# A change to a kernel

A Trainium2 kernel in raw Bass. Each change is traced through the code before it is run; then its result is given, and at the end why.

## The inputs

From the reference program:

~~~python
kernel_name = 'mk_adaln_d1_jaxref_r8_361d2b'
_drawn_inputs = setup_inputs
def setup_inputs(seed: int=0):
    np.random.seed(seed)
    _w = jnp.asarray
    def _L0_attn_setup():
        import jax, jax.numpy as jnp
        import numpy as np
        import math
        B, T, E = (2, 256, 256)
        G, QPG, D = (4, 4, 128)
        def sinusoidal_pe(t, d, dtype):
            pos = jnp.arange(t, dtype=jnp.float32)[:, None]
            i = jnp.arange(0, d, 2, dtype=jnp.float32)
            inv_freq = jnp.exp(-(jnp.log(10000.0) * i / d))
            ang = pos * inv_freq
            pe = jnp.zeros((t, d), dtype=jnp.float32)
            pe = pe.at[:, 0::2].set(jnp.sin(ang)).at[:, 1::2].set(jnp.cos(ang))
            return pe.astype(dtype)
        key = jax.random.key(seed)
        ks = jax.random.split(key, 6)
        s = lambda fan_in: 1.0 / math.sqrt(fan_in)
        return {'x': jax.random.normal(ks[0], (B, T, E), dtype=jnp.float32), 'wq': jax.random.uniform(ks[1], (E, G * QPG * D), jnp.float32, -s(E), s(E)), 'bq': jax.random.uniform(ks[2], (G * QPG * D,), jnp.float32, -s(E), s(E)), 'wkv': jax.random.uniform(ks[3], (E, 2 * G * D), jnp.float32, -s(E), s(E)), 'bkv': jax.random.uniform(ks[4], (2 * G * D,), jnp.float32, -s(E), s(E)), 'wo': jax.random.uniform(ks[5], (G * QPG * D, E), jnp.float32, -s(G * QPG * D), s(G * QPG * D))}
    _L0_attn_in = _L0_attn_setup()
    def _L0_ffn_setup():
        import jax, jax.numpy as jnp
        import numpy as np
        NUM_EXPERTS_PER_TOK = 2
        key = jax.random.key(seed)
        k1, k2, k3, k4 = jax.random.split(key, 4)
        B, S, D, O, E = (4, 256, 256, 256, 8)
        x = jax.random.normal(k1, (B, S, D), dtype=jnp.float32)
        gate_w = jax.random.normal(k2, (E, D), dtype=jnp.float32) * (1.0 / np.sqrt(D))
        expert_w = jax.random.normal(k3, (E, O, D), dtype=jnp.float32) * (1.0 / np.sqrt(D))
        expert_b = jax.random.normal(k4, (E, O), dtype=jnp.float32) * 0.01
        return {'x': x, 'gate_w': gate_w, 'expert_w': expert_w, 'expert_b': expert_b}
    _L0_ffn_in = _L0_ffn_setup()
    _L0_c = _w((lambda *s: np.random.randn(*s).astype(np.float32) * 0.05)(2, 256))
    _L0_wmod = _w((lambda *s: np.random.randn(*s).astype(np.float32) * 0.05)(256, 6 * 256) * 256 ** (-0.5))
    _d = {'L0_attn_x': _L0_attn_in['x'], 'L0_attn_wq': _L0_attn_in['wq'], 'L0_attn_bq': _L0_attn_in['bq'], 'L0_attn_wkv': _L0_attn_in['wkv'], 'L0_attn_bkv': _L0_attn_in['bkv'], 'L0_attn_wo': _L0_attn_in['wo'], 'L0_ffn_gate_w': _L0_ffn_in['gate_w'], 'L0_ffn_expert_w': _L0_ffn_in['expert_w'], 'L0_ffn_expert_b': _L0_ffn_in['expert_b'], 'L0_c': _L0_c, 'L0_wmod': _L0_wmod}
    _x0 = _d['L0_attn_x']
    _d['L0_attn_x'] = jax.random.normal(jax.random.fold_in(jax.random.key(seed), 1), (2, 1024, 256), dtype=_x0.dtype)
    del _x0
    return _d
def setup_inputs(seed=0):
    import zlib
    import numpy as np
    out = dict(_drawn_inputs(seed))
    spreads = {}
    factors = {'L0_attn_wq': 6.173,
     'L0_attn_bq': 8.0,
     'L0_attn_wkv': 3.393,
     'L0_attn_bkv': 5.693,
     'L0_attn_wo': 3.031,
     'L0_ffn_expert_b': 38.134}
    for name, (base, spread) in spreads.items():
        noise = np.random.default_rng([zlib.crc32(name.encode()), seed]).standard_normal(out[name].shape)
        drawn = base * np.exp(spread * noise) if base else spread * noise
        out[name] = jnp.asarray(drawn.astype(out[name].dtype))
    for name, factor in factors.items():
        out[name] = (out[name] * factor).astype(out[name].dtype)
    return out
~~~

## The kernel

This version passes the check below. Parts that the changes do not touch are left out, as marked.

~~~python
from contextlib import ExitStack
import numpy as np
import concourse.bass as bass
from concourse import mybir
F32 = mybir.dt.float32
F32R = mybir.dt.float32r
BF16 = mybir.dt.bfloat16
U32 = mybir.dt.uint32
ALU = mybir.AluOpType
ACT = mybir.ActivationFunctionType
AXIS_X = mybir.AxisListType.X
P = 128
B, T, E = 2, 1024, 256
G, QPG, D = 4, 4, 128
HEADS = G * QPG
KE = E // P
NT = T // P
CH = 512
NC = T // CH
TPC = CH // P
EXPERTS, O = 8, 256
# ... lines 22 to 30 left out
HALF = NT // 2
SLOTS = FREE * NT + EXPERTS - 1
SLOTS1 = FREE * HALF + EXPERTS - 1
ALL_SLOTS = SLOTS + SLOTS1
# ... lines 35 to 37 left out
LATER_MIXES = EXPERTS - 2
# ... lines 39 to 74 left out
ROWS = ["ga1", "ga0", "gb0", "sb0", "cb0", "sb1", "cb1", "gb1"]
# ... lines 76 to 101 left out
def adaln_block(nc, x, wq, bq, wkv, bkv, wo, gate_w, expert_w, expert_b, c_in, wmod, out):
    ctx = ExitStack()
    with ctx:
        def sem(name):
            return ctx.enter_context(nc.semaphore(name))
# ... lines 107 to 126 left out
        acc = sb("acc", [P, B * NT, E])
# ... lines 128 to 165 left out
        xs = acc
# ... lines 167 to 187 left out
        earlier = at("earlier", [P, P], F32, side_at)
# ... lines 189 to 195 left out
        row_of = {"ga1": gate_row1[:, :], "ga0": mod_rows0[:, 0, :], "gb0": mod_rows0[:, 1, :],
                  "sb0": mod_rows0[:, 2, :], "cb0": mod_rows0[:, 3, :],
                  "gb1": mod_rows1[:, 0, :], "sb1": mod_rows1[:, 1, :], "cb1": mod_rows1[:, 2, :]}
        spread_of = {"ga1": spread_g[:, :, :], "ga0": spread_a, "gb0": spread_b,
                     "sb0": spread_g[:, :, :], "cb0": spread0[:, :, :], "sb1": spread1[:, 0:KE, :],
                     "cb1": spread1[:, KE:2 * KE, :], "gb1": spread1[:, 2 * KE:3 * KE, :]}
        column_of = {"ga1": (MOD_GA, 1), "ga0": (MOD_GA, 0), "gb0": (MOD_GB, 0), "sb0": (MOD_SB, 0), "cb0": (MOD_CB, 0),
                     "sb1": (MOD_SB, 1), "cb1": (MOD_CB, 1), "gb1": (MOD_GB, 1)}
# ... lines 204 to 244 left out
        we_hi = at("we_hi", [P, KE, EXPERTS, O], F32R, kv_at)
        we_lo = at("we_lo", [P, KE, EXPERTS, O], F32R, kv_at + 16384)
# ... lines 247 to 249 left out
        bias_raw = at("bias_raw", [FREE, EXPERTS * O], F32, h_at)
        y_slot = at("y_slot", [P, SLOT_OUT, O], F32, h_at)
# ... lines 252 to 260 left out
        bias_planes = moe("bias_planes", [P, EXPERTS, O], F32R)
        slot_hi = [moe(f"slot_hi{i}", [P, KE, P], F32R) for i in range(SLOT_PLANES)]
        slot_lo = [moe(f"slot_lo{i}", [P, KE, P], F32R) for i in range(SLOT_PLANES)]
        bias_ones = moe("bias_ones", [P, P], F32R)
# ... lines 265 to 300 left out
        coef = tight("coef", [P, HALF, EXPERTS])
# ... lines 302 to 305 left out
        h2_hi = [moe(f"h2_hi{i}", [P, KE, P], F32R) for i in range(2)]
        h2_lo = [moe(f"h2_lo{i}", [P, KE, P], F32R) for i in range(2)]
        y_even = moe("y_even", [P, 2, O])
        y_odd = moe("y_odd", [P, 2, O])
        y_sum = at("y_sum", [P, HALF, O], F32, pt_at)
        slot_dram = nc.dram_tensor("slot_rows_dram", [SLOTS * P, E], F32, kind="Internal").ap()
        y_dram = nc.dram_tensor("slot_out_dram", [SLOTS * P, O], F32, kind="Internal").ap()
        slot_dram1 = nc.dram_tensor("slot_rows_dram1", [SLOTS1 * P, E], F32, kind="Internal").ap()
        y_dram1 = nc.dram_tensor("slot_out_dram1", [SLOTS1 * P, O], F32, kind="Internal").ap()
        ps_s = ctx.enter_context(nc.psum_tensor("ps_s", [P, 2, T], F32))
        ps_t = ctx.enter_context(nc.psum_tensor("ps_t", [P, 2, CH], F32))
        ps_o = ctx.enter_context(nc.psum_tensor("ps_o", [P, CH], F32))
# ... lines 318 to 326 left out
        def slot_bank(s):
            return kv_bank(s % 2) if s < SLOTS else (ps_o, ps_m)[s % 2]
        def turn_bank(u):
            return ps_o if u % 2 == 0 else kv_bank(2)
        def gate_bank(u):
            return kv_bank(3) if u < HALF else ps_m
        def late_bank(d, e2):
            return kv_bank((e2 + 2) % 4)
# ... lines 335 to 366 left out
        slot_t, slot_hi_set, slot_lo_set, slot_mm, slot_out = (
            sem("slot_t"), sem("slot_hi_set"), sem("slot_lo_set"), sem("slot_mm"), sem("slot_out"))
# ... lines 369 to 380 left out
        xn2_set, h2_hi_set, h2_lo_set = (
            sem("xn2_set"), sem("h2_hi_set"), sem("h2_lo_set"))
        coef_step, coef_set, first_mixed = sem("coef_step"), sem("coef_set"), sem("first_mixed")
        moe_mm, mixed = sem("moe_mm"), sem("mixed")
        ysum_set, yout_set, out_done = sem("ysum_set"), sem("yout_set"), sem("out_done")
# ... lines 386 to 397 left out
        def _(sp):
            sp.dma_start(c_rows[:, :], c_in).then_inc(c_in_set, 16)
            for c in range(NC):
                tiles = slice(c * TPC, (c + 1) * TPC)
# ... lines 402 to 410 left out
            for b in range(1, B):
                tiles = slice(b * NT, (b + 1) * NT)
# ... lines 413 to 422 left out
            for b in range(B):
# ... lines 424 to 428 left out
                if b == 0:
# ... lines 430 to 433 left out
                    sp.dma_start(acc[:, NT:2 * NT, :], x_tiles[:, NT:2 * NT, :]).then_inc(x1_sum_in, 16)
# ... lines 435 to 452 left out
            for i, (lo, hi) in enumerate(((0, 4), (4, 12), (12, HELD_SLOTS))):
                sp.dma_start(slot_rows[:, lo:hi, :], slot_v[:, lo:hi, :]).then_inc(slots_in[i], 16)
            sp.dma_start(slot_rows_more[:, :, :], slot_v[:, HELD_SLOTS:SLOTS, :]).then_inc(slots_in[3], 16)
            for s in range(SLOTS):
                sp.wait_ge(slot_out, s + 1)
# ... lines 458 to 460 left out
            for i, lo in enumerate(NEAR_PIECES):
# ... lines 462 to 464 left out
                sp.dma_start(slot_rows1[:, lo:hi, :], slot1_v[:, lo:hi, :]).then_inc(slots_in[i % 4], 16)
# ... lines 466 to 468 left out
            def store_mixed(d):
                sp.wait_ge(yout_set, d + 1)
                sp.dma_start(out_tiles[:, NT + HALF + d, :], y_sum[:, d, :]).then_inc(out_done, 16)
            def store_slot(s):
                sp.wait_ge(slot_out, SLOTS + s + 1)
# ... lines 474 to 492 left out
        def _(pool):
# ... lines 494 to 504 left out
            def inverse_deviations(lo, hi, count):
                pool.wait_ge(var_set, count)
                pool.tensor_tensor(rstd[:, lo:hi], var_eps[:, lo:hi], neg_half[:, lo:hi],
# ... lines 508 to 510 left out
            def cut_wkv(b, parts):
                for i in parts:
                    hi, lo = ((wk_hi, wk_lo), (wv_hi, wv_lo))[i]
                    for k in range(KE):
                        pool.wait_ge(wkv_hi_set, 4 * b + 2 * i + k + 1)
                        pool.tensor_tensor(lo[:, k, :, :], wkv_raw[:, k, :, i, :], hi[:, k, :, :].bitcast(F32),
                                           ALU.subtract).then_inc(wkv_lo_set, 1)
            def clear_sums(b):
                pool.wait_ge(ht_mm[b], NC * KE)
                pool.memset(acc[:, b * NT:(b + 1) * NT, :], 0.0).then_inc(acc_zero, 1)
            def keys_lo(units):
                for u in units:
                    c, g = divmod(u, G)
                    part = slice(c * CH, (c + 1) * CH)
# ... lines 525 to 536 left out
            def second_hidden_lo():
                for u in range(NC * KE):
                    c, k = divmod(u, KE)
                    part = slice(c * CH, (c + 1) * CH)
# ... lines 541 to 543 left out
            def cut_wq(n, par):
# ... lines 545 to 548 left out
                pool.tensor_scalar(wq_hi[par][:, :, :], wq_raw[:, :, :], 1.0, 1.0, ALU.mult,
                                   ALU.mult).then_inc(wq_hi_set, 1)
# ... lines 551 to 553 left out
            def cut_wo(n, par, b):
                pool.wait_ge(wo_in, (n + 1) * 16)
                if b == 1:
                    if n == HEADS:
                        pool.wait_ge(side_set, side_count("rows", ROWS.index("ga1")))
                    pool.tensor_tensor(wo_raw[:, :], wo_raw[:, :], gate_row1[:, :], ALU.mult).then_inc(wo_scaled, 1)
# ... lines 560 to 563 left out
                pool.tensor_scalar(wo_hi[par][:, :], wo_raw[:, :], 1.0, 1.0, ALU.mult,
                                   ALU.mult).then_inc(wo_hi_set, 1)
# ... lines 566 to 568 left out
            def queries_lo(n, par, c):
                part = slice(c * CH, (c + 1) * CH)
# ... lines 571 to 573 left out
            def spread_columns(names):
                for name in names:
                    v, b = column_of[name]
                    for k in range(KE):
                        pool.tensor_scalar(spread_of[name][:, k, :], ident[:, :], 0.0, modt[:, v, k, b:b + 1],
                                           ALU.mult, ALU.add).then_inc(spread_set, 1)
# ... lines 580 to 597 left out
            def bias_tables():
                flat = bias_planes[0:FREE, :, :].rearrange("p x o -> p (x o)")
# ... lines 600 to 602 left out
                pool.memset(bias_ones[:, :].bitcast(F32), -1.0).then_inc(bias_set, 1)
                pool.memset(bias_planes[:, :, :].bitcast(F32), 0.0).then_inc(bias_step, 1)
                pool.wait_ge(bias_step, 2)
                pool.wait_ge(bias_in, 16 * FREE)
                pool.tensor_scalar(flat, bias_raw[:, :], 1.0, 1.0, ALU.mult, ALU.mult).then_inc(bias_step, 1)
                pool.wait_ge(bias_step, 3)
                pool.tensor_scalar(flat, flat.bitcast(F32), bias_sign[:, 0:1], 1.0, ALU.mult,
                                   ALU.mult).then_inc(bias_step, 1)
# ... lines 611 to 615 left out
            def near_row(m):
# ... lines 617 to 620 left out
                pool.tensor_tensor(row, row, row_of["cb1"], ALU.mult).then_inc(row1_step, 1)
                pool.wait_ge(row1_step, m + 1)
                pool.tensor_tensor(row, row, row_of["sb1"], ALU.add).then_inc(row1_set, 1)
            def late_row(d):
                m = HALF + d
                pool.wait_ge(rs2_set, m + 1)
                pool.tensor_scalar(xn2[:, d, :], acc[:, NT + m, :], mv2[:, m, 0:1], rs2[:, m:m + 1],
                                   ALU.subtract, ALU.mult).then_inc(xn2_set, 1)
            def first_residual(i):
# ... lines 630 to 633 left out
                pool.tensor_tensor(acc[:, i, :], acc[:, i, :], mod_rows0[:, 0, :], ALU.mult).then_inc(xga_set, 1)
                pool.wait_ge(xga_set, i + 1)
                pool.tensor_tensor(acc[:, i, :], acc[:, i, :], x_rows[:, i, :], ALU.add).then_inc(x1_set, 1)
            def hidden_row(i):
# ... lines 638 to 642 left out
                pool.tensor_scalar(row, acc[:, i, :], r_mv[:, i, 0:1], rstd[:, i:i + 1],
                                   ALU.subtract, ALU.mult).then_inc(rows_step, 1)
                pool.wait_ge(rows_step, 3 * i + 2)
                pool.tensor_tensor(row, row, mod_rows0[:, 3, :], ALU.mult).then_inc(rows_step, 1)
                pool.wait_ge(rows_step, 3 * i + 3)
                pool.tensor_tensor(row, row, mod_rows0[:, 2, :], ALU.add).then_inc(row_set, 1)
# ... lines 649 to 657 left out
            def frame(n, l, b):
# ... lines 659 to 678 left out
                if b == 1 and l + 2 == HEADS:
                    pool.wait_ge(q_mm, NC * B * HEADS)
                    pool.wait_ge(wo_cut, B * HEADS)
                    spread_columns(("sb1", "cb1", "gb1"))
# ... lines 683 to 724 left out
            def gather(j):
# ... lines 726 to 728 left out
                if j == NT:
                    for i in range(SLOT_OUT):
                        pool.wait_ge(y_stored[i], 16 * len(range(i, ALL_SLOTS, SLOT_OUT)))
# ... lines 732 to 757 left out
        def _(pe):
# ... lines 759 to 769 left out
            def held_late(out_ap, a, b, start, stop, a_lo_at=None):
                nc.tensor.matmul(out_ap, a[0], b[0], start=start, stop=False)
                nc.tensor.matmul(out_ap, a[0], b[1], start=False, stop=False)
                if a_lo_at:
                    pe.wait_ge(*a_lo_at)
                return nc.tensor.matmul(out_ap, a[1], b[0], start=False, stop=stop)
# ... lines 776 to 782 left out
            for _ in range(WARM_TURNS):
                pe.transpose(ps_o[:, 0:P], ident[:, :], ident[:, :])
            def modulate(pair):
                pe.wait_ge(wmod_in[pair], 32 if pair == 2 else 16)
                for i, m in enumerate(MOD_PAIRS[pair]):
                    for et in range(KE):
                        at_col = (i * KE + et) * B
                        for k in range(KE):
                            last = pe.matmul((kv_bank(2), ps_m, ps_o)[pair][:, at_col:at_col + B],
# ... lines 792 to 824 left out
            pe.transpose(ps_o[:, 0:nb], bias_rows[:, :], ident[0:nb, 0:nb])
            for k in range(KE):
                last = pe.transpose(ps_o[:, 64 + EXPERTS * k:64 + EXPERTS * (k + 1)],
                                    gate_rows[:, k * P:(k + 1) * P], ident[0:EXPERTS, 0:EXPERTS])
            last.then_inc(rows_t, 1)
            def queries(n, par, b, c, bank=ps_m):
                pe.wait_ge(wq_cut, n + 1)
                tokens = slice(c * CH, (c + 1) * CH)
                for k in range(KE):
                    last = moving_late(bank[:, :], (wq_hi[par][:, k, :], wq_lo[par][:, k, :]),
                                       (h_hi[b][:, k, tokens], h_lo[b][:, k, tokens]), k == 0, k == KE - 1)
                last.then_inc(q_mm, 1)
            def score_piece(n, par, g, q, first, at_start=False):
# ... lines 838 to 845 left out
                rows = slice(i * P, (i + 1) * P)
                col = score_offset(i) + c0
                keys = slice(c0, c0 + w)
                if whole:
                    last = nc.tensor.matmul(ps_s[:, 0, 0:P], raw[:, 0, 0:P], k_whole[:, g, :], start=True, stop=True)
                else:
                    last = held_late(ps_s[:, i % 2, col:col + w], (q_hi[par][:, rows], q_lo[par][:, rows]),
# ... lines 853 to 870 left out
            def weigh_values(n, g, q, first):
# ... lines 872 to 874 left out
                if q in LAST_STEP:
                    pe.wait_ge(pt_hi_set, n * NS + (q + 1))
                    last = nc.tensor.matmul(ps_o[:, CH - P:CH], v_whole[:, c, g, :], pt_whole[:, :],
                                            start=False, stop=True)
                else:
                    pe.wait_ge(pt_hi_set, n * NS + (q + 1))
                    lo = (max(j, c * TPC) - c * TPC) * P
                    last = moving_late(ps_o[:, lo:CH], (v_hi[:, j, g, :], v_lo[:, j, g, :]),
                                       (pt_hi[:, q % PT, lo:CH], pt_lo[:, q % PT, lo:CH]), j == 0, False,
                                       (pt_lo_set, n * CUTS + cuts_before(q + 1)))
                last.then_inc(pv_mm, 1)
            def project(n, par, c, pair):
                if pair == 0:
# ... lines 888 to 890 left out
                for i in range(2):
                    rows = slice((2 * pair + i) * P, (2 * pair + i + 1) * P)
                    last = held_late(ps_m[:, i * E:(i + 1) * E], (o_hi[c][:, rows], o_lo[c][:, rows]),
                                     (wo_hi[par][:, :], wo_lo[par][:, :]), True, True,
                                     (o_lo_set, n * NC + (c + 1)) if pair == 0 and i == 0 else None)
                last.then_inc(y_mm, 1)
            def turn_weights(u):
                e2, k = divmod(u, KE)
# ... lines 899 to 903 left out
                for i in range(2):
                    for h in range(KE):
                        col = (i * KE + h) * P
                        last = pe.transpose(kv_bank(2 + u % 2)[:, col:col + P],
                                            we_raw[:, 2 * e2 + i, h, k * P:(k + 1) * P], ident[:, :])
# ... lines 909 to 1004 left out
            def keys(b, u):
# ... lines 1006 to 1010 left out
                tokens = slice(c * CH, (c + 1) * CH)
# ... lines 1012 to 1020 left out
            def values(b, j):
# ... lines 1022 to 1031 left out
                for k in range(KE):
                    w = [t[:, k, :, :].rearrange("p g d -> p (g d)") for t in (wv_hi, wv_lo)]
                    last = held_late(ps_t[:, j % 2, :], (h_hi[b][:, k, s:s + P], h_lo[b][:, k, s:s + P]), w,
                                     k == 0, k == KE - 1)
                last.then_inc(kv_mm, 1)
            for b in range(B):
# ... lines 1038 to 1058 left out
                queries(n0, 0, b, 1, ps_o)
# ... lines 1060 to 1086 left out
            def slot_product(s, e):
# ... lines 1088 to 1092 left out
                elif s >= 2:
                    pe.wait_ge(slot_out, s - 1)
                pe.wait_ge(slot_hi_set, s + 1)
                bank = slot_bank(s)[:, 0:O]
                i = s % SLOT_PLANES
                nc.tensor.matmul(bank, bias_ones[:, :], bias_planes[:, bass.ds(e, 1), :].rearrange("p x o -> p (x o)"),
                                 start=True, stop=False)
                for k in range(KE):
                    w = [t[:, k, bass.ds(e, 1), :].rearrange("p x o -> p (x o)") for t in (we_hi, we_lo)]
                    last = held_late(bank, (slot_hi[i][:, k, :], slot_lo[i][:, k, :]), w,
# ... lines 1103 to 1108 left out
                    pe.wait_ge(late_read, HALF)
                elif u >= 2:
                    pe.wait_ge(late_read, u - 1)
                if u < HALF:
                    pe.wait_ge(row1_set, u + 1)
                    src = x_rows1[:, u, :]
                else:
                    pe.wait_ge(xn2_set, u - HALF + 1)
                    src = xn2[:, u - HALF, :]
                for k in range(KE):
                    last = pe.transpose(turn_bank(u)[:, k * P:(k + 1) * P], src[:, k * P:(k + 1) * P], ident[:, :])
                last.then_inc(late_turn, 1)
            def gate(u):
                pe.wait_ge(late_read, u + 1)
                if u == HALF:
                    pe.wait_ge(y_add, 4 * B * HEADS)
                for k in range(KE):
                    src = row_t1[:, u % 2, k, :] if u < HALF else h2[:, u - HALF, k, :]
                    last = pe.matmul(gate_bank(u)[:, (u % HALF) * EXPERTS:(u % HALF + 1) * EXPERTS], src, gate_t[:, k, :],
                                     start=k == 0, stop=k == KE - 1)
                last.then_inc(gate_mm, 1)
            def rank_again():
                pe.wait_ge(near["logits_set"], 1)
                pe.wait_ge(n_count_set, 1)
                pe.wait_ge(tables_set, 8)
                pe.matmul(kv_bank(3)[:, 0:(HALF + 1) * EXPERTS], every1[:, :], n_before[:, :, :].rearrange("p n e -> p (n e)"),
                          start=True, stop=False)
                pe.matmul(kv_bank(3)[:, 0:HALF * EXPERTS], earlier1[:, :], n_both[:, :, :].rearrange("p n e -> p (n e)"),
                          start=False, stop=True).then_inc(rank_mm, 1)
            def experts(d, e2):
                if e2 == 0:
                    pe.wait_ge(h2_hi_set, d + 1)
                if d == 0:
                    if e2 == 1:
                        pe.wait_ge(rank_set, 1)
                    if e2 == 2:
# ... lines 1145 to 1159 stand in the diff
            turn_after = {2: 0, 3: 1, 5: 2, 7: 3, 11: 4, 13: 5, 15: 6, 17: 7}
            gate_after = {4: 0, 5: 1, 7: 2, 9: 3, 15: 4, 17: 5, 19: 6, 20: 7}
            for s in range(SLOTS):
                if s + 2 < SLOTS:
                    turn_slot(s + 2)
                slot_product(s, first_e[s])
                if s in (1, 3):
                    pe.wait_ge(y_add, n * 4 + 2 + s // 2)
                    project(n, 1, 1, s // 2)
                if s in gate_after:
                    gate(gate_after[s])
                if s in turn_after:
                    late_step(turn_after[s])
                if s == 13:
                    rank_again()
            for d in range(HALF):
                for e2 in range(EXPERTS // 2):
                    if d == 1 and e2 == DENSE_EARLY:
                        for s in range(SLOTS, ALL_SLOTS):
                            if s + 2 < ALL_SLOTS:
                                turn_slot(s + 2)
                            slot_product(s, near_e[s - SLOTS])
                    experts(d, e2)
                    if d == 0 and e2 == 1:
                        pe.wait_ge(n_place_set, 1)
                        near_e.extend(chosen(n_expert_u, SLOTS1))
                    if d == 1 and e2 in (DENSE_EARLY - 2, DENSE_EARLY - 1):
                        turn_slot(SLOTS + e2 - (DENSE_EARLY - 2))
        @block.scalar
        def _(act):
            def keep_hi(dst, src, scale=1.0):
                return nc.scalar.activation(dst, src, ACT.Copy, scale=scale)
            act.wait_ge(rows_used, 1)
            nc.scalar.activation(sig_tmp[:, 0, :], silu_c[:, :, :].rearrange("p k b -> p (k b)"), ACT.Exp,
                                 scale=-1.0).then_inc(sig_exp, 1)
            act.dma_start(bias_rows[0:HEADS, :], bq.rearrange("(h d) -> h d", d=D)).then_inc(small_in, 16)
            act.dma_start(bias_rows[HEADS:HEADS + G, :], bkv_v[0, :, :]).then_inc(small_in, 16)
# ... lines 1197 to 1231 left out
            def probs_hi(n, q, first):
# ... lines 1233 to 1236 left out
                lo = (max(j, c * TPC) - c * TPC) * P
                dst = pt_whole[:, :] if q in LAST_STEP else pt_hi[:, q % PT, lo:CH]
                keep_hi(dst, ps_t[:, q % 2, lo:CH]).then_inc(pt_hi_set, 1)
            def output_hi(n, c, first):
# ... lines 1241 to 1243 left out
                keep_hi(o_hi[c][:, :], ps_o[:, :]).then_inc(o_hi_set, 1)
# ... lines 1245 to 1312 left out
            def side_read(b, l, q):
# ... lines 1314 to 1317 left out
                if kind == "rows":
                    dst, width = row_of[ROWS[i]], E
# ... lines 1320 to 1332 left out
            def slot_finish(s):
# ... lines 1334 to 1336 left out
                nc.scalar.activation(y_slot[:, s % SLOT_OUT, :], slot_bank(s)[:, 0:O], ACT.Copy).then_inc(slot_out, 1)
# ... lines 1338 to 1343 left out
            def hidden2_hi(d):
                act.wait_ge(late_read, HALF + d + 1)
                if d >= 2:
                    act.wait_ge(moe_mm, (d - 1) * 4)
                keep_hi(h2_hi[d % 2][:, :, :], h2[:, d, :, :]).then_inc(h2_hi_set, 1)
# ... lines 1349 to 1359 left out
            def mix_first(d):
# ... lines 1361 to 1363 left out
                if d >= 2:
                    act.wait_ge(ysum_set, 2 * (d - 2) + 1)
                act.wait_ge(moe_mm, d * 4 + 1)
                for e, y in ((0, y_even), (1, y_odd)):
                    nc.scalar.activation(y[:, par, :], late_bank(d, 0)[:, e * O:(e + 1) * O], ACT.Identity,
                                         scale=coef[:, d, e:e + 1]).then_inc(first_mixed, 1)
# ... lines 1370 to 1373 left out
            def weights_hi(u):
                e2, k = divmod(u, KE)
                act.wait_ge(we_t, u + 1)
                keep_hi(we_hi[:, k, 2 * e2:2 * e2 + 2, :].rearrange("p x o -> p (x o)"),
# ... lines 1378 to 1434 left out
            for s in range(SLOTS, ALL_SLOTS):
                if s + 2 < ALL_SLOTS:
# ... lines 1437 to 1442 left out
                if s + 2 == ALL_SLOTS:
                    weigh(SLOT_JOINS)
            weigh(SLOT_JOINS + 1)
            slot_finish(ALL_SLOTS - 1)
# ... lines 1447 to 1454 left out
        def _(dve):
# ... lines 1456 to 1459 left out
            nc.vector.tensor_scalar(sig_tmp[:, 1, :], sig_tmp[:, 0, :], 1.0, None, ALU.add).then_inc(dve_step, 1)
# ... lines 1461 to 1463 left out
            nc.vector.tensor_tensor(flat_c, flat_c, sig_tmp[:, 2, :], ALU.mult).then_inc(silu_set, 1)
            def row_stats(b, lo, hi):
                for i in range(lo, hi):
                    nc.vector.bn_stats(stats[:, i, :], xs[:, b * NT + i, :]).then_inc(ln_step, 1)
            def deviations(b, lo, hi):
                for i in range(lo, hi):
# ... lines 1470 to 1472 left out
                nc.vector.tensor_scalar(var_eps[:, lo:hi], mv[:, lo:hi, 1], EPS, None, ALU.add).then_inc(var_set, 1)
            def modulation_columns(pair):
                dve.wait_ge(modt_mm, pair + 1)
                for i in range(2):
                    cols = slice(i * KE * B, (i + 1) * KE * B)
                    last = nc.vector.tensor_scalar(modt[:, 2 * pair + i, :, :].rearrange("p k b -> p (k b)"),
                                                   (kv_bank(2), ps_m)[pair][:, cols], float(i), None, ALU.add)
                last.then_inc(modt_set, 1)
            def gate_columns():
                dve.wait_ge(modt_mm, 3)
                g = ps_o[:, 0:2 * KE * B]
                nc.vector.tensor_scalar(g_sign[:, :], g, 0.0, 2.0, ALU.is_ge, ALU.mult).then_inc(dve_step, 1)
                nc.vector.tensor_scalar(g_size[:, :], g, -1.0, 0.25, ALU.mult, ALU.max).then_inc(dve_step, 1)
# ... lines 1486 to 1488 left out
                nc.vector.scalar_tensor_tensor(modt[:, MOD_GA:MOD_GB + 1, :, :].rearrange("p m k b -> p (m k b)"),
                                               g_sign[:, :], -1.0, g_size[:, :], ALU.add, ALU.mult).then_inc(modt_set, 1)
            def normalise_first(c):
                dve.wait_ge(rstd_set, c + 1)
                for i in range(c * TPC, (c + 1) * TPC):
                    nc.vector.tensor_scalar(xs[:, i, :], xs[:, i, :], mv[:, i, 0:1], rstd[:, i:i + 1],
                                            ALU.subtract, ALU.mult).then_inc(xn_set, 1)
# ... lines 1496 to 1503 left out
            def first_hidden_lo(u):
                c, k = divmod(u, KE)
                part = slice(c * CH, (c + 1) * CH)
# ... lines 1507 to 1516 left out
            nc.vector.tensor_copy(qk_bias[:, :], ps_o[:, 0:HEADS + G])
            nc.vector.tensor_copy(gate_t[:, :, :].rearrange("p k e -> p (k e)"),
                                  ps_o[:, 64:64 + KE * EXPERTS]).then_inc(rows_set, 1)
            def kv_raw_part(b, u):
# ... lines 1521 to 1534 left out
                if u < G * NC:
                    c, g = divmod(u, G)
                    last = nc.vector.scalar_tensor_tensor(raw_of(b, u), kv_bank(u),
                                                          qk_bias[:, HEADS + g:HEADS + g + 1],
                                                          pos[:, c * CH:(c + 1) * CH], ALU.add, ALU.add)
                else:
                    last = nc.vector.tensor_tensor(raw_of(b, u), ps_t[:, u % 2, :], v_bias[:, :], ALU.add)
                last.then_inc(kv_raw, 1)
            def second_shift():
                dve.wait_ge(rstd_set, NC + 1)
                nc.vector.scalar_tensor_tensor(var_eps[:, :], mv[:, :, 0], -1.0, rstd[:, :], ALU.mult,
                                               ALU.mult).then_inc(shift_set, 1)
            def keys_lo(b, u):
                c, g = divmod(u, G)
                part = slice(c * CH, (c + 1) * CH)
# ... lines 1550 to 1552 left out
                nc.vector.scalar_tensor_tensor(k_lo[:, g, part], raw_of(b, u), SCALE, k_hi[:, g, part].bitcast(F32),
                                               ALU.mult, ALU.subtract).then_inc(k_cut, 1)
            def mask_tile(n, i):
# ... lines 1556 to 1558 left out
                nc.vector.tensor_tensor(own, own, mask[:, :], ALU.add).then_inc(masked, 1)
# ... lines 1560 to 1565 left out
            def probs_lo(n, q):
# ... lines 1567 to 1570 left out
                lo = (max(j, c * TPC) - c * TPC) * P
                nc.vector.tensor_tensor(pt_lo[:, q % PT, lo:CH], ps_t[:, q % 2, lo:CH],
                                        pt_hi[:, q % PT, lo:CH].bitcast(F32), ALU.subtract).then_inc(pt_lo_set, 1)
            def output_lo(n, c):
                dve.wait_ge(o_hi_set, n * NC + (c + 1))
                nc.vector.tensor_tensor(o_lo[c][:, :], ps_o[:, :], o_hi[c][:, :].bitcast(F32),
                                        ALU.subtract).then_inc(o_lo_set, 1)
            def queries_raw(n, g, b, c, r, after=None, bank=ps_m):
# ... lines 1579 to 1585 left out
                nc.vector.scalar_tensor_tensor(raw[:, c, :], bank[:, :], bias, pos[:, c * CH:(c + 1) * CH],
                                               ALU.add, ALU.add).then_inc(q_raw, 1)
            def queries_lo(n, par, c):
                part = slice(c * CH, (c + 1) * CH)
# ... lines 1590 to 1592 left out
            def sum_inverse(n, par, c):
                part = slice(c * TPC, (c + 1) * TPC)
                dve.wait_ge(exp_set, n * NT + (c + 1) * TPC)
                nc.vector.reciprocal(rsum[:, par, part], sums[:, par, part]).then_inc(rsum_set, 1)
            def add_projection(n, par, b, c, pair):
                dve.wait_ge(y_mm, n * 4 + (2 * c + pair + 1))
                if pair == 0:
                    dve.wait_ge(rsum_set, n * NC + (c + 1))
                for i in range(2):
                    tile = c * TPC + 2 * pair + i
                    row = acc[:, b * NT + tile, :]
                    last = nc.vector.scalar_tensor_tensor(row, ps_m[:, i * E:(i + 1) * E],
                                                          rsum[:, par, tile:tile + 1], row, ALU.mult, ALU.add)
# ... lines 1606 to 1668 left out
            def row_statistics(i):
# ... lines 1670 to 1672 left out
                nc.vector.bn_stats(r_stats[:, :], acc[:, i, :]).then_inc(r_dve, 1)
# ... lines 1674 to 1676 left out
                nc.vector.tensor_scalar(var_eps[:, i:i + 1], r_mv[:, i, 1:2], EPS, None, ALU.add).then_inc(r_ve_set, 1)
            def tiles_of(table):
                return table.unsqueeze(1).to_broadcast([P, NT, EXPERTS])
            def choose_first(q):
# ... lines 1681 to 1695 left out
                if q == 10:
                    dve.wait_ge(r_egap_set, 1)
                    nc.vector.tensor_scalar(r_wsum[:, :], r_egap[:, :], 1.0, None, ALU.add).then_inc(r_dve, 1)
# ... lines 1699 to 1706 left out
                    nc.vector.tensor_tensor(r_both[:, :, :], r_pick[:, 0, :, :], r_pick[:, 1, :, :],
                                            ALU.add).then_inc(r_dve, 1)
                if q == 11:
                    dve.wait_ge(r_dve, done + 6)
                    nc.vector.tensor_tensor(r_weight[:, 1, :], r_egap[:, :], r_weight[:, 0, :], ALU.mult)
                    nc.vector.memset(r_before[:, 0, :], 0.0)
                    nc.vector.tensor_copy(r_before[:, 1, :], r_both[:, 0, :]).then_inc(r_dve, 1)
                    for i in range(1, NT):
                        dve.wait_ge(r_dve, done + 6 + i)
                        nc.vector.tensor_tensor(r_before[:, i + 1, :], r_before[:, i, :], r_both[:, i, :],
                                                ALU.add).then_inc(*((r_dve, 1) if i + 1 < NT else (r_count_set, 1)))
            def place_rows(q):
# ... lines 1719 to 1722 left out
                if q == 5:
# ... lines 1724 to 1730 left out
                    nc.vector.tensor_reduce(used_slots[:, :], r_cube[:, :, :], AXIS_X, ALU.add).then_inc(r_dve, 1)
                if q == 6:
                    step(3)
                    nc.vector.tensor_tensor(r_order[:, :, :], r_order[:, :, :], tiles_of(used_slots[:, :]),
                                            ALU.mult).then_inc(r_dve, 1)
                    step(4)
                    nc.vector.tensor_reduce(slot_end[:, :], r_order[:, :, :], AXIS_X, ALU.add).then_inc(r_dve, 1)
                if q == 7:
# ... lines 1739 to 1746 left out
                    nc.vector.scalar_tensor_tensor(r_rank[:, 0:NT, :], tiles_of(slot_base[:, :]), float(P),
                                                   r_rank[:, 0:NT, :], ALU.mult, ALU.add).then_inc(r_dve, 1)
                if q == 8:
                    step(7)
                    nc.vector.tensor_reduce(slot_expert[:, 0:SLOTS], slot_cube[:, :, :], AXIS_X, ALU.add).then_inc(r_dve, 1)
                    step(8)
                    for f in range(FREE):
                        nc.vector.tensor_tensor(r_pick[:, f, :, :], r_pick[:, f, :, :], r_rank[:, 0:NT, :],
                                                ALU.mult).then_inc(r_dve, 1)
                if q == 9:
                    step(9)
                    nc.vector.tensor_copy(slot_expert_u[:, 0:SLOTS], slot_expert[:, 0:SLOTS])
                    for f in range(FREE):
                        step(10 + f)
                        nc.vector.tensor_reduce(r_place[:, f, :], r_pick[:, f, :, :], AXIS_X, ALU.add).then_inc(r_dve, 1)
# ... lines 1762 to 1764 left out
            def weights_lo(u):
                e2, k = divmod(u, KE)
                dve.wait_ge(we_hi_set, u + 1)
                hi, lo = [t[:, k, 2 * e2:2 * e2 + 2, :].rearrange("p x o -> p (x o)") for t in (we_hi, we_lo)]
                nc.vector.tensor_tensor(lo, kv_bank(2 + u % 2), hi.bitcast(F32), ALU.subtract).then_inc(we_lo_set, 1)
# ... lines 1770 to 1775 left out
            def statistics(m):
                dve.wait_ge(y_add, 4 * (B * HEADS - 1) + m // 2 + 1)
                nc.vector.bn_stats(st2[:, m, :], acc[:, NT + m, :]).then_inc(ln2_step, 1)
# ... lines 1779 to 1781 left out
                nc.vector.tensor_scalar(ve2[:, m:m + 1], mv2[:, m, 1:2], EPS, None, ALU.add).then_inc(ve2_set, 1)
            def near_scale(m):
# ... lines 1784 to 1786 left out
                nc.vector.tensor_scalar(x_rows1[:, m, :], acc[:, NT + m, :], mv2[:, m, 0:1], rs2[:, m:m + 1],
                                        ALU.subtract, ALU.mult).then_inc(near_scaled, 1)
            for b in range(B):
                n0 = b * HEADS
                nk = G * NC
                if b == 0:
# ... lines 1793 to 1818 left out
                    queries_raw(n0, 0, b, 1, 0, after=(ht_lo[0], NC * KE), bank=ps_o)
                    kv_raw_part(b, nk + 1)
                    queries_lo(n0, 0, 1)
                else:
# ... lines 1823 to 1826 left out
                    queries_raw(n0, 0, b, 1, 0, after=(k_cut, nk * (b + 1)), bank=ps_o)
# ... lines 1828 to 1866 left out
            def weights_of(c, done):
                dve.wait_ge(c["egap_set"], 1)
                nc.vector.tensor_scalar(c["wsum"][:, :], c["egap"][:, :], 1.0, None, ALU.add).then_inc(c["step"], 1)
# ... lines 1870 to 1872 left out
                nc.vector.tensor_tensor(c["weight"][:, 1, :], c["egap"][:, :], c["weight"][:, 0, :],
                                        ALU.mult).then_inc(c["step"], 1)
            def near_counts():
                c, done = near, 2 * HALF + 3
                dve.wait_ge(c["step"], done)
                nc.vector.tensor_tensor(n_both[:, :, :], c["pick"][:, 0, :, :], c["pick"][:, 1, :, :],
                                        ALU.add).then_inc(c["step"], 1)
# ... lines 1880 to 1882 left out
                for i in range(1, HALF):
                    dve.wait_ge(c["step"], done + 1 + i)
                    nc.vector.tensor_tensor(n_before[:, i + 1, :], n_before[:, i, :], n_both[:, i, :],
                                            ALU.add).then_inc(*((c["step"], 1) if i + 1 < HALF else (n_count_set, 1)))
            def near_places(part):
# ... lines 1888 to 1891 left out
                if part == 0:
# ... lines 1893 to 1898 left out
                    nc.vector.tensor_reduce(n_used[:, :], n_cube[:, :, :], AXIS_X, ALU.add).then_inc(step_at, 1)
                    step(3)
                    nc.vector.tensor_tensor(n_order[:, :, :], n_order[:, :, :], tiles_of(n_used[:, :]),
                                            ALU.mult).then_inc(step_at, 1)
                    step(4)
                    nc.vector.tensor_reduce(n_end[:, :], n_order[:, :, :], AXIS_X, ALU.add).then_inc(step_at, 1)
                elif part == 1:
# ... lines 1906 to 1912 left out
                    nc.vector.scalar_tensor_tensor(n_rank[:, 0:HALF, :], tiles4(n_base[:, :]), float(P),
                                                   n_rank[:, 0:HALF, :], ALU.mult, ALU.add).then_inc(step_at, 1)
                    step(7)
                    nc.vector.tensor_reduce(n_expert[:, 0:SLOTS1], n_slot_cube[:, :, :], AXIS_X, ALU.add).then_inc(step_at, 1)
                else:
                    step(8)
                    for f in range(FREE):
                        nc.vector.tensor_tensor(near["pick"][:, f, :, :], near["pick"][:, f, :, :], n_rank[:, 0:HALF, :],
                                                ALU.mult).then_inc(step_at, 1)
                    step(9)
                    nc.vector.tensor_copy(n_expert_u[:, 0:SLOTS1], n_expert[:, 0:SLOTS1])
                    for f in range(FREE):
                        step(10 + f)
                        nc.vector.tensor_reduce(n_place[:, f, :], near["pick"][:, f, :, :], AXIS_X,
                                                ALU.add).then_inc(step_at, 1)
                    step(13)
                    nc.vector.tensor_copy(n_place_u[:, :, :], n_place[:, :, :]).then_inc(n_place_set, 1)
            def coefficients():
                c, done = late, 2 * HALF + 6
                dve.wait_ge(c["step"], done)
                for f, part in enumerate((coef, coef2)):
                    nc.vector.tensor_tensor(part[:, :, :], c["pick"][:, f, :, :],
                                            c["weight"][:, f, :].unsqueeze(2).to_broadcast([P, HALF, EXPERTS]),
                                            ALU.mult).then_inc(coef_step, 1)
                dve.wait_ge(coef_step, 2)
                nc.vector.tensor_tensor(coef[:, :, :], coef[:, :, :], coef2[:, :, :], ALU.add).then_inc(coef_set, 1)
            def hidden2(d):
                dve.wait_ge(late_turn, HALF + d + 1)
                for k in range(KE):
                    last = nc.vector.tensor_scalar(h2[:, d, k, :], turn_bank(d)[:, k * P:(k + 1) * P],
                                                   modt[:, MOD_CB, k, 1:2], modt[:, MOD_SB, k, 1:2], ALU.mult, ALU.add)
                last.then_inc(late_read, 1)
            def hidden2_lo(d):
                dve.wait_ge(h2_hi_set, d + 1)
                nc.vector.tensor_tensor(h2_lo[d % 2][:, :, :], h2[:, d, :, :], h2_hi[d % 2][:, :, :].bitcast(F32),
                                        ALU.subtract).then_inc(h2_lo_set, 1)
            def finish(d):
                par = d % 2
                dve.wait_ge(mixed, (d + 1) * LATER_MIXES)
                nc.vector.tensor_tensor(y_sum[:, d, :], y_even[:, par, :], y_odd[:, par, :], ALU.add).then_inc(ysum_set, 1)
                dve.wait_ge(ysum_set, 2 * d + 1)
                nc.vector.tensor_tensor(y_sum[:, d, :], y_sum[:, d, :], row_of["gb1"], ALU.mult).then_inc(ysum_set, 1)
# ... lines 1955 to 1960 stand in the diff
                    if e % 2 == 0:
                        dve.wait_ge(moe_mm, d * 4 + e // 2 + 1)
                    if e < 4:
                        dve.wait_ge(first_mixed, 2 * d + e - 1)
                    else:
                        dve.wait_ge(mixed, d * LATER_MIXES + e - 3)
                    y = (y_even, y_odd)[e % 2][:, par, :]
                    nc.vector.scalar_tensor_tensor(y, late_bank(d, e // 2)[:, (e % 2) * O:(e % 2 + 1) * O],
                                                   coef[:, d, e:e + 1], y, ALU.mult, ALU.add).then_inc(mixed, 1)
                    for j in joins.get(e, ()):
                        join(j)
            def join_part(j, k):
                first, second, o = picked[:, 0, j, :], picked[:, 1, j, :], 2 * j
                if k == 0:
                    w = (r_weight if j < NT else near["weight"])[:, 1, j % NT:j % NT + 1]
                    dve.wait_ge(weighed, j + 1)
                    nc.vector.scalar_tensor_tensor(first, second, w, first, ALU.mult, ALU.add).then_inc(join_step, 1)
                elif k == 1:
                    dve.wait_ge(join_step, o + 1)
                    nc.vector.tensor_tensor(first, first, row_of["gb0" if j < NT else "gb1"], ALU.mult).then_inc(join_step, 1)
                else:
                    dve.wait_ge(join_step, o + 2)
                    nc.vector.tensor_tensor(first, first, acc[:, j, :], ALU.add).then_inc(joined_set, 1)
            def join(j):
                for k in range(JOIN_OPS):
                    join_part(j, k)
            n = B * HEADS - 1
            slot_lower(1)
            output_lo(n, 1)
            for s in range(SLOTS):
                if s + 2 < SLOTS:
                    slot_lower(s + 2)
                if s == 0:
                    near_scale(0)
                    statistics(2)
                    near_scale(1)
# ... lines 1997 to 2009 left out
                if s in (13, 16, 17, 18):
                    hidden2((13, 16, 17, 18).index(s))
                if s == 12:
                    picks_of(near)
                    near_counts()
                if s == 14:
                    weights_of(near, 2 * HALF + 3 + HALF)
                    near_places(0)
                if s == 15:
                    near_places(1)
                    near_places(2)
                if s in (18, 20):
                    hidden2_lo((s - 18) // 2)
                if s == 22:
                    best_two(late)
                    best_index(late)
                    picks_of(late)
                    weights_of(late, 2 * HALF + 3)
                    coefficients()
            mix(0, {})
            finish(0)
            hidden2_lo(2)
            mix(1, {}, range(2, 2 * DENSE_EARLY - 2))
            slot_lower(SLOTS)
            mix(1, {}, range(2 * DENSE_EARLY - 2, 2 * DENSE_EARLY))
            slot_lower(SLOTS + 1)
            for s in range(SLOTS, ALL_SLOTS):
                if s + 2 < ALL_SLOTS:
                    slot_lower(s + 2)
                for o in range(joins_by(s - SLOTS), joins_by(s - SLOTS + 1)):
                    join_part(*divmod(o, JOIN_OPS))
            for j in range(SLOT_JOINS, NT):
                join(j)
            mix(1, {}, range(2 * DENSE_EARLY, EXPERTS))
            finish(1)
            hidden2_lo(3)
# ... lines 2046 to 2053 stand in the diff
_OUTS = [((B, T, E), 'float32')]
def kernel(**inputs):
    import numpy as _np
    import concourse.bacc as _bacc
    from concourse import mybir as _mybir
    from concourse.bass_utils import run_bass_kernel_spmd as _run
    nc = _bacc.Bacc("TRN2", target_bir_lowering=False, num_devices=1)
    arrays, args = {}, []
    for name in _INS:
        a = _np.ascontiguousarray(inputs[name])
        arrays[f"in_{name}_dram"] = a
        args.append(nc.dram_tensor(f"in_{name}_dram", a.shape, _mybir.dt.from_np(a.dtype), kind="ExternalInput").ap())
    for i, (shape, dtype) in enumerate(_OUTS):
        dt = _mybir.dt.from_np(_np.dtype(dtype))
        args.append(nc.dram_tensor(f"out_{i}_dram", shape, dt, kind="ExternalOutput").ap())
    adaln_block(nc, *args)
    r = _run(nc, [arrays], core_ids=[0])
    return r.results[0]["out_0_dram"]
~~~

## The check

Each version is built for the chip and then run in the instruction-level simulator with its race detector on. The run must end, and the outputs must be finite and agree with the reference within bounds. A version can fail by a data race, a semaphore race, a deadlock, NaN or inf, wrong values, a read of memory that it has not written, or a refusal by the build. The simulator fills memory that was never written with NaN and refuses most reads of bytes that still belong to an earlier tile.

## Change 1, to the kernel above

~~~diff
--- before.py
+++ after.py
@@ -1145,15 +1145,19 @@
                         pe.wait_ge(slot_out, SLOTS)
                 else:
                     pe.wait_ge(*((first_mixed, 2 * d) if e2 == 0 else (mixed, (d - 1) * LATER_MIXES + 2 * e2)))
-                bank = late_bank(d, e2)
-                pair = slice(2 * e2, 2 * e2 + 2)
-                nc.tensor.matmul(bank, bias_ones[:, :], bias_planes[:, pair, :].rearrange("p x o -> p (x o)"),
-                                 start=True, stop=False)
-                for k in range(KE):
-                    w = [t[:, k, pair, :].rearrange("p x o -> p (x o)") for t in (we_hi, we_lo)]
-                    last = held_late(bank, (h2_hi[d % 2][:, k, :], h2_lo[d % 2][:, k, :]), w, False, k == KE - 1,
-                                     (h2_lo_set, d + 1) if e2 == 0 and k == 0 else None)
-                last.then_inc(moe_mm, 1)
+                last_pair = 2 * e2 + 2 == EXPERTS and d + 1 == HALF
+                for lo in range(2 * e2, 2 * e2 + 2, 1 if last_pair else 2):
+                    these = slice(lo, lo + 1 if last_pair else lo + 2)
+                    bank = late_bank(d, e2)[:, 0:(these.stop - lo) * O] if lo % 2 == 0 else ps_o[:, 0:O]
+                    if lo % 2:
+                        pe.wait_ge(slot_out, ALL_SLOTS)
+                    nc.tensor.matmul(bank, bias_ones[:, :], bias_planes[:, these, :].rearrange("p x o -> p (x o)"),
+                                     start=True, stop=False)
+                    for k in range(KE):
+                        w = [t[:, k, these, :].rearrange("p x o -> p (x o)") for t in (we_hi, we_lo)]
+                        last = held_late(bank, (h2_hi[d % 2][:, k, :], h2_lo[d % 2][:, k, :]), w, False, k == KE - 1,
+                                         (h2_lo_set, d + 1) if e2 == 0 and k == 0 else None)
+                    last.then_inc(moe_mm, 1)
             n = B * HEADS - 1
             for q in range(NS - LAG, NS):
                 weigh_values(n, G - 1, q, False)
@@ -1955,6 +1959,21 @@
                 dve.wait_ge(ysum_set, 2 * d + 2)
                 nc.vector.tensor_tensor(y_sum[:, d, :], y_sum[:, d, :], acc[:, NT + HALF + d, :],
                                         ALU.add).then_inc(yout_set, 1)
+            def finish_last():
+                d, par = HALF - 1, (HALF - 1) % 2
+                y = y_even[:, par, :]
+                dve.wait_ge(mixed, d * LATER_MIXES + LATER_MIXES - 2)
+                nc.vector.tensor_tensor(y, y, y_odd[:, par, :], ALU.add).then_inc(mixed, 1)
+                for e, bank in ((EXPERTS - 2, late_bank(d, EXPERTS // 2 - 1)), (EXPERTS - 1, ps_o)):
+                    dve.wait_ge(moe_mm, d * 4 + 4 + e % 2)
+                    dve.wait_ge(mixed, d * LATER_MIXES + e - 1)
+                    nc.vector.scalar_tensor_tensor(y, bank[:, 0:O], coef[:, d, e:e + 1], y,
+                                                   ALU.mult, ALU.add).then_inc(mixed, 1)
+                dve.wait_ge(mixed, d * LATER_MIXES + LATER_MIXES + 1)
+                nc.vector.tensor_tensor(y_sum[:, d, :], y, row_of["gb1"], ALU.mult).then_inc(ysum_set, 1)
+                dve.wait_ge(ysum_set, 2 * d + 1)
+                nc.vector.tensor_tensor(y_sum[:, d, :], y_sum[:, d, :], acc[:, NT + HALF + d, :],
+                                        ALU.add).then_inc(yout_set, 1)
             def mix(d, joins, some=range(2, EXPERTS)):
                 par = d % 2
                 for e in some:
@@ -2046,8 +2065,9 @@
             mix(2, {5: (NT,)})
             finish(2)
             join(NT + 1)
-            mix(3, {5: (NT + 2,)})
-            finish(3)
+            mix(3, {}, range(2, EXPERTS - 2))
+            finish_last()
+            join(NT + 2)
             join(JOINS - 1)
 _INS = ['L0_attn_x', 'L0_attn_wq', 'L0_attn_bq', 'L0_attn_wkv', 'L0_attn_bkv', 'L0_attn_wo', 'L0_ffn_gate_w',
         'L0_ffn_expert_w', 'L0_ffn_expert_b', 'L0_c', 'L0_wmod']
~~~

### Trace

1. The diff, hunk by hunk.
 - PE `experts`: for `d + 1 == HALF` and the last expert pair, the one 512-column product becomes two 256-column products. The first goes to `late_bank(d, e2)[:, 0:O]`, the second to `ps_o[:, 0:O]` after `pe.wait_ge(slot_out, ALL_SLOTS)`. Each increments `moe_mm`.
 - DVE: a new `finish_last` touches `y_even`, `y_odd`, `y_sum`, `coef`, `late_bank(d, EXPERTS // 2 - 1)`, `ps_o`, `row_of["gb1"]`, `acc`, and the semaphores `mixed`, `moe_mm`, `ysum_set`, `yout_set`.
 - DVE tail: `mix(3, ...)` is cut to experts 2 to 5, `finish(3)` becomes `finish_last()`, and `join(NT + 2)` moves after it.

2. Constants: NT = 8, HALF = 4, EXPERTS = 8, O = 256, LATER_MIXES = 6. FREE is not printed. The split triggers only at d = 3, e2 = 3.

3. Shapes on an ordinary trip, d = 0, e2 = 0: `range(0, 2, 2)` gives lo = 0, `these = slice(0, 2)`, and the bank slice is `0:512`. That is the old product, with one `moe_mm` increment. A middle trip, d = 2, e2 = 1: lo = 2, `slice(2, 4)`, even, one increment. The last, d = 3, e2 = 3: `range(6, 8, 1)` gives lo = 6 with `slice(6, 7)` and bank `0:256`, then lo = 7 with `slice(7, 8)` and `ps_o[:, 0:256]`. The weights and the bias are each 256 columns wide, equal to the output. `slot_product` already multiplies the same single-expert width. Each product lies inside one 2 KiB bank.

4. Accumulation bits. Each product starts with the bias matmul at `start=True` over its own 256 columns, and every later matmul writes those same columns. The Trainium skill's PSUM page says that the first matmul clears the bits of the whole bank. Could that harm the other expert? `late_bank(3, 3)` is `kv_bank(1)` and expert 7 uses `ps_o`, a separate tensor. No second group is open in either bank, so nothing is lost.

5. Is `kv_bank(1)` free when expert 6 is written? The unchanged wait is `(mixed, (d - 1) * LATER_MIXES + 2 * e2)` = 12 + 6 = 18. Full mixes of d = 0, 1, 2 give 3 × 6 = 18, and the eighteenth is expert 7 of d = 2, which reads that bank. The wait stands before the loop and covers the first product.

6. Is `ps_o` free when expert 7 is written? Its late users are `turn_bank(u)` for even u and `slot_bank(s)` for s >= SLOTS.
 - For turns, ACT reads the first HALF and DVE reads the last HALF in `hidden2`, and both increment `late_read`. `hidden2_hi(d)` waits for `late_read` at HALF + d + 1, and PE waits for `h2_hi_set` at d + 1. At d = 3 that is `late_read` 8, all the turns.
 - For slots, ACT reads `slot_bank(s)[:, 0:O]` and increments `slot_out` on that activation. One increment per slot makes the last value ALL_SLOTS, so the new wait covers all those reads, whichever parity holds.
 - Might `turn_slot` also use `ps_o`? Its bank is left out. `slot_product` waits for `slot_hi_set` at s + 1, and the slot's cuts feed its products, whose results `slot_finish` copies. The printed lines show no `ps_o` reader after the last slot.

7. Could the new wait hang? PE issues every late slot product at `d == 1 and e2 == DENSE_EARLY`, long before d = 3. ACT's loop over `range(SLOTS, ALL_SLOTS)` is followed by `slot_finish(ALL_SLOTS - 1)`. None of those depends on PE's d = 3 product. The wait is reached with its producers already issued.

8. `moe_mm` by hand. Before d = 3 it is 12. Pairs 0, 1, 2 bring 13, 14, 15; expert 6 brings 16, expert 7 brings 17. `mix(3)` waits 14 at e = 2 and 15 at e = 4. `finish_last` waits 12 + 4 + 0 = 16 for expert 6 and 12 + 4 + 1 = 17 for expert 7. Each wait names exactly its producer. `mix_first(3)` waits 13. The extra increment falls after every older wait on that semaphore that is printed; only PE increments it.

9. `mixed` by hand. It is 18 before `mix(3)`. Experts 2 to 5 wait `first_mixed` 7 and 8, then `mixed` 19 and 20, and leave 22. `finish_last` first waits 18 + 6 - 2 = 22, then adds `y_odd` into `y` and brings 23. Expert 6 waits 18 + 6 - 1 = 23 and brings 24. Expert 7 waits 18 + 7 - 1 = 24 and brings 25. The multiply by `gb1` waits 18 + 7 = 25. The VectorE page says that a read after a write on this engine needs a semaphore; each link of the chain has one. Later waits on `mixed` by PE end at 18, so the extra counts cannot release one early.

10. `ysum_set` by hand. Three full `finish` calls give 6. The multiply brings 7, and the final add waits 2 × 3 + 1 = 7. The old final value 8 no longer occurs. Who needs 8? `mix_first` asks at most 2 × (3 - 2) + 1 = 3, and only the old `finish(3)` asked 8, which is gone. `yout_set` rises to 4, as `store_mixed(3)` requires.

11. Values. Experts 0 to 5 are held in `y_even` and `y_odd` for parity 1. Their sum, plus coefficient times expert 6, plus coefficient times expert 7, is scaled by `gb1` and added to `acc`. No expert is counted twice: `range(2, EXPERTS - 2)` is 2, 3, 4, 5. The bias enters once per expert through `these`. Only summation order changes.

12. Operand legality and first writes. `scalar_tensor_tensor(y, bank[:, 0:O], coef..., y, ...)` has one PSUM tensor input and an SBUF output, the form already in `mix`. All names are earlier tensors. `y_even` parity 1 is written by `mix_first(3)`, whose wait `ysum_set` 3 comes after `finish(1)` read it.

13. Bank collision: DVE may read `kv_bank(1)` while PE writes `ps_o`. These are different banks. DVE reads `ps_o` only after `moe_mm` 17, raised by the last matmul there, and the printed PE program issues nothing after it.

14. The moved `join(NT + 2)`. `join_part` waits `join_step` at 2j + 1 and 2j + 2, so joins must stay in ascending order. The sequence is NT, NT + 1, NT + 2, JOINS - 1, still ascending if JOINS - 1 is NT + 3; that definition is left out, but the relative order is unchanged. Could the store queue deadlock? Its tail is left out. `finish_last` waits only on `mixed`, `moe_mm` and `ysum_set`, none raised by a store; join waits on `weighed` and `join_step`. A store may wait longer, yet no printed line makes DVE wait for it.

15. Weighing. No fault follows from the printed lines. The riskiest new access is the write of expert 7 into `ps_o`, after late slots and turns used it; `pe.wait_ge(slot_out, ALL_SLOTS)` together with the `h2_hi_set` chain closes it. The counts of `mixed`, `moe_mm` and `ysum_set` agree at every step. The forecast is that the version passes, with the residue in the omitted `turn_slot` and store lines.

Verdict before the run: it passes the check (chance of passing: 92 in 100).

### Result

The version passed the check. It also gave the right result on a Trainium2 chip.

## Why change 1 passed

A near version failed with a data race:

~~~text
PsumBankConflict: PSUM bank conflict (core 0): DVE READ(ps_s) and the earlier PE WRITE(ps_s) both use PSUM bank 1, partitions 0-31, and nothing orders them: the earlier instruction is PE instruction #5286 and engine DVE is only synchronized with PE instructions through #5279.
Prior Instruction I-8606 :  PE Matmult out=[dt.float32@ps_s_set+768:[[2048, 128], [1, 256]]] in=[dt.float32r@we_hi_154_set+3840:[[4096, 128], [1, 256]], dt.float32r@h2_lo1_211_set+128:[[256, 128], [1, 128]]] start_tensor_calc=False stop_tensor_calc=True tile_size=(128, 128) tile_position=(0, 0)  update:S[moe_mm]++1
[cut]
~~~

From that version to this one:

~~~diff
--- before.py
+++ after.py
@@ -1149,5 +1149,7 @@
                 for lo in range(2 * e2, 2 * e2 + 2, 1 if last_pair else 2):
                     these = slice(lo, lo + 1 if last_pair else lo + 2)
-                    bank = late_bank(d, e2)[:, (lo % 2) * O:(lo % 2 + these.stop - lo) * O]
+                    bank = late_bank(d, e2)[:, 0:(these.stop - lo) * O] if lo % 2 == 0 else ps_o[:, 0:O]
+                    if lo % 2:
+                        pe.wait_ge(slot_out, ALL_SLOTS)
                     nc.tensor.matmul(bank, bias_ones[:, :], bias_planes[:, these, :].rearrange("p x o -> p (x o)"),
                                      start=True, stop=False)
@@ -1960,11 +1962,11 @@
             def finish_last():
                 d, par = HALF - 1, (HALF - 1) % 2
-                y, bank = y_even[:, par, :], late_bank(d, EXPERTS // 2 - 1)
+                y = y_even[:, par, :]
                 dve.wait_ge(mixed, d * LATER_MIXES + LATER_MIXES - 2)
                 nc.vector.tensor_tensor(y, y, y_odd[:, par, :], ALU.add).then_inc(mixed, 1)
-                for e in (EXPERTS - 2, EXPERTS - 1):
+                for e, bank in ((EXPERTS - 2, late_bank(d, EXPERTS // 2 - 1)), (EXPERTS - 1, ps_o)):
                     dve.wait_ge(moe_mm, d * 4 + 4 + e % 2)
                     dve.wait_ge(mixed, d * LATER_MIXES + e - 1)
-                    nc.vector.scalar_tensor_tensor(y, bank[:, (e % 2) * O:(e % 2 + 1) * O], coef[:, d, e:e + 1], y,
+                    nc.vector.scalar_tensor_tensor(y, bank[:, 0:O], coef[:, d, e:e + 1], y,
                                                    ALU.mult, ALU.add).then_inc(mixed, 1)
                 dve.wait_ge(mixed, d * LATER_MIXES + LATER_MIXES + 1)
~~~

Splitting the last pair lets DVE work on expert 6 while PE still computes expert 7. DVE's `dve.wait_ge(moe_mm, d * 4 + 4 + e % 2)` is 16 for expert 6 and says nothing about the product that raises 17.

The place to break is therefore the bank. In the near version both halves lay in `late_bank(d, e2)`, expert 7 at `(lo % 2) * O`. The message shows this: a DVE read of `ps_s` against a PE write at `ps_s_set+768`, 256 columns, updating `moe_mm`, both in PSUM bank 1, with DVE synchronized only through PE #5279 while the write is #5286. Column 768 is column 256 of bank 1, which fits expert 7's half; the DVE instruction is not named, so it is likely the expert 6 read in `finish_last`.

The columns are disjoint, but the Trainium skill's PSUM page makes bank × quadrant the unit of collision. Here `if lo % 2 == 0 else ps_o[:, 0:O]` puts expert 7 in another bank, so the unordered overlap is harmless. `pe.wait_ge(slot_out, ALL_SLOTS)` orders that write after ACT's slot reads of `ps_o`, and the `late_read` to `h2_hi_set` chain orders it after DVE's turn reads.

The trace in hindsight. The forecast was right. Step 13 decided it: DVE's read of one bank may run beside PE's write of the other. Steps 6 and 8 supply the freed `ps_o` and the counts 16 and 17, which recount correctly; so do 18 to 25 on `mixed` and 7 on `ysum_set`.

Step 14 left the store queue and `JOINS - 1` open, and step 6 left `turn_slot`'s bank open; both rested on omitted lines. The pass settles them for the simulator, and the chip gave the right result.

Step 15 ranked the reuse of `ps_o` as riskiest; the near version's fault was the shared bank, which step 13 had closed.

To carry over. When one PSUM product is split so that another engine reads the first half while TensorE writes the second, check that the halves lie in different banks, and that the new bank's earlier readers are waited for.
